# A change to a kernel

A Trainium2 kernel in raw Bass. Each change is traced through the code before it is run; then its result is given, and at the end why.

## The inputs

The reference program's inputs, by name, type and shape:

~~~text
x: float32 [16, 256, 512]
ctx_2048: float32 [16, 256, 512]
L0_attn_ln_gamma: float32 [512]
L0_attn_ln_beta: float32 [512]
L0_attn_W_in: float32 [1536, 512]
L0_attn_b_in: float32 [1536]
L0_attn_short_w: float32 [1536, 3]
L0_attn_short_b: float32 [1536]
L0_attn_k: float32 [512, 1024]
L0_attn_conv_bias: float32 [512]
L0_attn_W_out: float32 [512, 512]
L0_attn_b_out: float32 [512]
L0_xattn_ssm_kernel: float32 [32, 512]
L0_xattn_D: float32 [32]
L0_ffn_w1: float32 [2048, 512]
L0_ffn_w2: float32 [512, 2048]
~~~

## The kernel

This version passes the check below. Parts that the changes do not touch are left out, as marked.

~~~python
from contextlib import ExitStack
import concourse.bass as bass
from concourse import mybir
ALU = mybir.AluOpType
ACT = mybir.ActivationFunctionType
AX_X = mybir.AxisListType.X
F32 = mybir.dt.float32
F16 = mybir.dt.float16
BF16 = mybir.dt.bfloat16
U32 = mybir.dt.uint32
P = 128
T, B, D = 16, 256, 512
DC = D // P
E = 3 * D
EC = E // P
F = 2048
FC = F // P
TAPS = 3
WRAP = 2 * T
G8 = P // T
GROUPS = D // G8
HALF = B // P
# ... lines 23 to 28 stand in the diff
QMAX = 127.0
TINY = 1e-30
# ... lines 31 to 37 stand in the diff
    X1, V, X0 = range(3)
    PARTS = 4
    with ExitStack() as ctx:
        def sb(name, shape, dt=F32):
            return ctx.enter_context(nc.sbuf_tensor(name, shape, dt))
        def ps(name, shape, dt=F32):
            return ctx.enter_context(nc.psum_tensor(name, shape, dt))
        def sem(name):
            return ctx.enter_context(nc.semaphore(name))
        x_quad = sb("x_quad", [P, 2, QUAD, D])
# ... lines 48 to 79 left out
        part_raw = [view(x_quad[:, :, :, :], 0, (1, F)), view(x_quad[:, :, :, :], F, (1, F)),
                    *[view(w[name][:, :, :].bitcast(F32), 0, (1, F)) for name in ("w_hi", "w_lo")], view(u[:, :, :], 0, (1, F)),
                    *[view(conv_all[:, :, :, :], n * F, (1, F)) for n in range(3)]]
        part_q = [view(v_ct[:, :, :].bitcast(BF16), n * F, (1, F)) for n in range(2)]
        squares = v_tok[:, :]
        slot_bank = [ps(f"slot_bank{i}", [P, 2, 512]) for i in range(2)]
        turn_bank = [ps(f"turn_bank{i}", [P, 4, P]) for i in range(4)]
# ... lines 87 to 102 left out
        ch_full = sem("ch_full")
# ... lines 104 to 121 left out
        consts_made = sem("consts_made")
# ... lines 123 to 125 left out
        ssm_stored = sem("ssm_stored")
# ... lines 127 to 140 left out
        part_loaded = [sem(f"part_loaded{i}") for i in range(2 * PARTS)]
        squared = sem("squared")
        total_made = sem("total_made")
        summed = sem("summed")
        mean_made = sem("mean_made")
# ... lines 146 to 148 left out
        rounded = sem("rounded")
        ternary = sem("ternary")
        part_turned = sem("part_turned")
# ... lines 152 to 161 stand in the diff
        WOUT_AT = 2
        def raw_w_in(e):
            return view(x_quad[:, :, :, :], e * D, (1, D)) if e < 2 * QUAD else res[:, e - 2 * QUAD, :]
        FIRST_TURNS = KINDS + DC * NQ + DC + KINDS
        def w_bank(e):
            return turn_bank[e % 4 if e < KINDS else (DC * NQ + DC + e) % 4 if e < 2 * KINDS else e % KINDS]
        def x_bank(n):
            return turn_bank[(KINDS + n) % 4 if n < DC * NQ else n % 4]
        def wout_bank(j):
            return turn_bank[(KINDS + DC * NQ + j) % 4]
# ... lines 172 to 179 left out
        def chain_counts(hf, cc, piece):
            return ((hf * DC + cc) * 4 + piece) * 4
        def pieces_after(s):
            return [(cc, piece) for cc in range(DC) for piece in range(4) if 6 * cc + 5 + piece - (cc == DC - 1) == s]
        with nc.Block() as block:
            @block.sync
            def _(sp):
# ... lines 187 to 248 left out
                sp.dma_start(dram["k_scratch"].rearrange("(n p) l -> p n l", p=P), k_circle).then_inc(k_stored, 16)
                sp.wait_ge(ssm_ready, 1)
                sp.dma_start(dram["ssm_scratch"], ssm_pad).then_inc(ssm_stored, 16)
                def fill_blocks(first, count):
                    kd = dram["k_scratch"]
                    for c in range(G8):
                        sp.dma_start(w["block_diag"][c * T:(c + 1) * T, first:first + count, c * T:(c + 1) * T],
                                     bass.AP(kd.tensor, (first * G8 + c) * WRAP, [[1, T], [G8 * WRAP, count], [1, T]])).then_inc(bd_filled, 16)
# ... lines 257 to 267 left out
                for hf in range(HALF):
                    if hf + 1 < HALF:
                        load_quad(NQ + 2)
                        load_quad(NQ + 3)
# ... lines 272 to 277 stand in the diff
                            load_res(R + 2)
# ... lines 279 to 285 stand in the diff
                    hf, q = divmod(Q, NQ)
                    done = hf * DC
# ... lines 288 to 295 left out
                def turn_quad(Q):
                    for dc in range(DC):
# ... lines 298 to 306 left out
                        for t in range(QUAD):
                            last = nc.tensor.transpose(x_bank(n)[:, t, :],
                                                       quad_buf(Q)[:, t, dc * P:(dc + 1) * P], w["ident"][:, :])
                        last.then_inc(x_turned, 1)
# ... lines 311 to 352 left out
                                last = nc.tensor.transpose(out, conv[V][:, T - 1 - j, :], w["ident"][:, :])
                            elif piece == 1:
                                last = nc.tensor.transpose(out, v_tok[:, j * P:(j + 1) * P], w["ident"][:, :])
                            elif piece == 2:
                                last = nc.tensor.matmul(out, v_ct[:, j, :], w["block_diag"][:, T * cc + j, :], start=True, stop=True)
                            else:
                                last = nc.tensor.transpose(out, view(v_tok[:, :], j, (T, P)), w["ident"][:, :])
                        last.then_inc(ch_full, 1)
                def out_step(R):
# ... lines 362 to 370 left out
                    for cc in range(DC):
                        last = nc.tensor.matmul(slot_bank[R // 2 % 2][:, R % 2, :], y[:, cc, t, :], w["wout_t"][:, cc, :],
                                                start=(cc == 0), stop=(cc == DC - 1))
                    last.then_inc(out_full, 1)
                def turn_w_in(cc):
                    for k in range(KINDS):
# ... lines 377 to 382 left out
                        for dc in range(DC):
                            last = nc.tensor.transpose(w_bank(e)[:, dc, :], raw_w_in(e)[:, dc * P:(dc + 1) * P], w["ident"][:, :])
                        last.then_inc(w_turned, 1)
                def turn_w_out():
                    pe.wait_ge(wout_loaded, 16)
                    for j in range(DC):
                        pe.wait_ge(*turn_read(KINDS + DC * NQ + j - 4))
                        for dc in range(DC):
                            last = nc.tensor.transpose(wout_bank(j)[:, dc, :], wout_raw[:, j, dc * P:(dc + 1) * P], w["ident"][:, :])
                        last.then_inc(wout_turned, 1)
                def sum_matrix(m):
                    pe.wait_ge(total_made, m + 1)
                    if m == 0:
                        pe.wait_ge(consts_made, 2)
                        pe.wait_ge(y_done, 4 * HALF * DC)
                    else:
                        pe.wait_ge(part_done, 1)
                    nc.tensor.matmul(turn_bank[0][:, 0, m:m + 1], ones[:, :], total[:, m:m + 1], start=True, stop=True).then_inc(summed, 1)
                def turn_part(i):
                    pe.wait_ge(ternary, i + 1)
                    for hh in range(2):
                        if i >= 2:
                            pe.wait_ge(part_done, 2 * (i - 2) + hh + 1)
                        if i in (0, 2) and hh == 0:
                            pe.wait_ge(mean_made, i // 2 + 1)
                        out = turn_bank[2 * (i % 2) + hh][:, :, :].rearrange("p a b -> p (a b)").bitcast(BF16)
                        for j in range(FC // 2):
                            src = part_q[i % 2][:, (hh * FC // 2 + j) * P:(hh * FC // 2 + j + 1) * P]
                            last = nc.tensor.transpose(out[:, j * P:(j + 1) * P], src, w["ident16"][:, :])
                        last.then_inc(part_turned, 1)
# ... lines 413 to 416 left out
                for hf in range(HALF):
# ... lines 418 to 437 left out
                    more = hf + 1 < HALF
# ... lines 439 to 442 left out
                    chain_piece(hf, DC - 1, 2, [(x_lo_done, DC * (nxt + 1))] if more else ())
                    if more:
                        turn_quad(nxt + QUAD_AT["C"])
                    chain_piece(hf, DC - 1, 3, [(x_lo_done, DC * (nxt + 2))] if more else ())
                    for t in range(T):
                        out_step(hf * T + t)
                        if not more and t in RMS_AT:
                            sum_matrix(RMS_AT[t])
                        if not more and t in PART_AT:
# ... lines 452 to 457 stand in the diff
                    q = Q % NQ
                    for dc in range(DC):
                        n = DC * Q + dc
                        act.wait_ge(x_turned, n + 1)
                        nc.scalar.copy(x_hi[:, dc, q * 512:(q + 1) * 512], x_bank(n)[:, :, :].rearrange("p t b -> p (t b)")).then_inc(x_hi_done, 1)
                def slot(hf, s):
# ... lines 464 to 467 left out
                    src = slot_bank[n % 2][:, :, :].rearrange("p q n -> p (q n)")
# ... lines 469 to 471 left out
                    if n == 4:
                        act.wait_ge(k_stored, 16)
                        act.wait_ge(ssm_stored, 16)
# ... lines 475 to 477 left out
                    nc.scalar.activation(u[:, TAPS - 1 + t0:TAPS - 1 + t0 + T // 2, :].rearrange("p t b -> p (t b)"), src, ACT.Identity,
                                         scale=w["unscale"][:, e:e + 1], bias=w["bias"][:, e:e + 1]).then_inc(u_done, 1)
# ... lines 480 to 488 left out
                def chain_piece(hf, cc, piece):
# ... lines 490 to 492 left out
                    for k in range(4):
                        n = first + k
                        act.wait_ge(ch_full, n + 1)
                        bank = turn_bank[n % 4]
                        if piece == 0:
                            out = view(v_tok[:, :], 4 * k, (T, P), (1, 4))
                            nc.scalar.copy(out, bank[:, :, :].rearrange("p t c -> p c t")).then_inc(ch_copied, 1)
                        elif piece == 1:
                            nc.scalar.copy(v_ct[:, 4 * k:4 * k + 4, :], bank[:, :, :]).then_inc(ch_copied, 1)
                        else:
                            nc.scalar.copy(v_tok[:, k * 512:(k + 1) * 512], bank[:, :, :].rearrange("p g c -> p (g c)")).then_inc(ch_copied, 1)
# ... lines 504 to 507 left out
                def copy_w_in(i):
                    for e in range(i * KINDS, (i + 1) * KINDS):
                        act.wait_ge(w_turned, e + 1)
                        nc.scalar.copy(w["w_hi"][:, :, e * P:(e + 1) * P], w_bank(e)[:, :, :]).then_inc(w_hi_done, 1)
                def copy_w_out():
                    for j in range(DC):
                        act.wait_ge(wout_turned, j + 1)
                        nc.scalar.copy(w["wout_t"][:, :, j * P:(j + 1) * P], wout_bank(j)[:, :, :]).then_inc(wout_done, 1)
                def square(i):
                    act.wait_ge(part_loaded[i], 16)
                    if i == 0:
                        act.wait_ge(ch_full, 16 * HALF * DC)
# ... lines 520 to 525 stand in the diff
                        bank = turn_bank[2 * (i % 2) + hh][:, :, :].rearrange("p a b -> p (a b)").bitcast(BF16)
                        if i < PARTS:
                            out = view(w["w1_t"], (4 * i + 2 * hh) * P, (P, 2), (F, DC), (1, P))
                        else:
                            out = view(w["w2_t"], hh * (FC // 2) * D + (i - PARTS) * P, (D, FC // 2), (1, P))
                        src = view(bank, 0, (DC * P, 2), (P, DC), (1, P)) if i < PARTS else view(bank, 0, (P, FC // 2), (1, P))
                        nc.scalar.copy(out, src).then_inc(part_done, 1)
# ... lines 533 to 536 left out
                for hf in range(HALF):
                    for s in range(NSLOT):
                        slot(hf, s)
                        if hf == 0:
# ... lines 541 to 547 left out
                            if s in TURN_AT:
                                copy_w_in(TURN_AT[s])
                        for cc, piece in pieces_after(s):
                            chain_piece(hf, cc, piece)
                    if hf + 1 < HALF:
                        split_hi(NQ * (hf + 1) + QUAD_AT["T2"])
                    chain_piece(hf, DC - 1, 2)
                    if hf + 1 < HALF:
                        for q in ("C", 3, 9):
# ... lines 557 to 564 stand in the diff
                    dve.wait_ge(x_loaded[Q], 16)
                    for t in range(QUAD):
                        nc.vector.bn_stats(stats[:, Q, t, :], quad_buf(Q)[:, t, :]).then_inc(x_stats, 1)
                    for t in range(QUAD):
                        dve.wait_ge(x_stats, QUAD * Q + t + 1)
                        nc.vector.bn_aggr(meanvar[:, Q, t, :], stats[:, Q, t, :]).then_inc(x_agg, 1)
                def norm_quad(Q):
                    dve.wait_ge(x_rstd, Q + 1)
                    for t in range(QUAD):
                        x = quad_buf(Q)[:, t, :]
                        last = nc.vector.tensor_scalar(x, x, meanvar[:, Q, t, 0:1], rstd[:, Q, t:t + 1], ALU.subtract, ALU.mult)
                    last.then_inc(x_normed, 1)
                def split_lo(Q):
                    q = Q % NQ
                    for dc in range(DC):
                        n = DC * Q + dc
                        dve.wait_ge(x_hi_done, n + 1)
                        cols = slice(q * 512, (q + 1) * 512)
                        nc.vector.tensor_tensor(x_lo[:, dc, cols], x_bank(n)[:, :, :].rearrange("p t b -> p (t b)"), x_hi[:, dc, cols], ALU.subtract).then_inc(x_lo_done, 1)
# ... lines 584 to 636 left out
                def measure_w_in(i):
                    part = slice(i * KINDS, (i + 1) * KINDS)
                    for e in range(i * KINDS, (i + 1) * KINDS):
                        dve.wait_ge(times_gamma, e + 1)
                        last = nc.vector.tensor_reduce(row_max[:, e:e + 1], raw_w_in(e), AX_X, ALU.max, apply_absolute_value=True)
# ... lines 642 to 649 left out
                    link(nc.vector.tensor_tensor(w["bias"][:, part], w["bias"][:, part], b_in_col[:, part], ALU.add))
                    nc.vector.tensor_tensor(w["tap_scale"][:, part], w["unscale"][:, part], w["taps"][:, part, TAPS - 1], ALU.mult)
                    link(nc.vector.tensor_tensor(w["tap_bias"][:, part], w["bias"][:, part], w["taps"][:, part, TAPS - 1], ALU.mult))
                    nc.vector.tensor_tensor(w["tap_bias"][:, part], w["tap_bias"][:, part], short_b_col[:, part], ALU.add).then_inc(taps_ready, 1)
# ... lines 654 to 658 left out
                def long_kernels():
                    dve.wait_ge(k_loaded, 32)
                    dve.wait_ge(pads_made, 2)
                    nc.vector.tensor_copy(k_circle[:, :, 0:T - 1], k_raw[:, :, T + 1:WRAP])
                    link(nc.vector.tensor_copy(k_circle[:, :, T - 1:WRAP - 1], k_raw[:, :, 0:T]))
# ... lines 664 to 688 stand in the diff
                measure_w_in(0)
                norm_quad(0)
                norm_quad_stats(1)
                split_w_lo(0)
                split_lo(0)
# ... lines 694 to 711 stand in the diff
                            if s in MEASURE_AT:
                                measure_w_in(MEASURE_AT[s])
                            if s in TURN_AT:
                                split_w_lo(TURN_AT[s])
# ... lines 716 to 718 left out
                        if more and s in (12, 18):
                            norm_quad_stats(nxt + s // 6 - 2)
                        elif more and s in (15, 21):
                            norm_quad(nxt + s // 6 - 2)
                    if more:
                        split_lo(nxt)
                        split_lo(nxt + 1)
                    make_y(hf, DC - 1)
                    for t in range(T):
                        R = hf * T + t
                        if more and t + 2 in (3, 9):
                            norm_quad_stats(nxt + QUAD_AT[t + 2])
                        elif more and t + 1 in (3, 9):
                            norm_quad(nxt + QUAD_AT[t + 1])
# ... lines 733 to 742 stand in the diff
            @block.gpsimd
            def _(pool):
                def quad_rstd(Q):
                    pool.wait_ge(x_agg, QUAD * (Q + 1))
                    nc.gpsimd.tensor_scalar(rstd[:, Q, :], meanvar[:, Q, :, 1], EPS, None, ALU.add).then_inc(x_rstd0, 1)
                    pool.wait_ge(x_rstd0, Q + 1)
                    nc.gpsimd.tensor_tensor(rstd[:, Q, :], rstd[:, Q, :], w["neg_half"][:, 0:QUAD], ALU.pow).then_inc(x_rstd, 1)
                def res_rstd_of(R):
# ... lines 751 to 754 left out
                    nc.gpsimd.tensor_scalar(r_rstd[:, i:i + 1], r_meanvar[:, i, 1:2], EPS, None, ALU.add).then_inc(res_rstd0, 1)
# ... lines 756 to 761 left out
                nc.gpsimd.memset(w["ident"][:, :], 0.0).then_inc(ident_made, 1)
# ... lines 763 to 765 left out
                nc.gpsimd.memset(w["neg_half"][:, :], -0.5).then_inc(consts_made, 1)
# ... lines 767 to 781 left out
                for hf in range(HALF):
                    more = hf + 1 < HALF
# ... lines 784 to 787 left out
                    for t in range(T):
# ... lines 789 to 791 left out
                        if not more and t in RMS_AT:
                            m = RMS_AT[t]
                            pool.wait_ge(mean_made, m + 1)
                            nc.gpsimd.tensor_tensor(rms[:, m:m + 1], rms[:, m:m + 1], w["neg_half"][:, 0:1], ALU.pow).then_inc(rms_made, 1)
class Head:
    def __init__(self, c, r=None):
        self.c, self.r = c, r
        self.buf = c % 2
    def back(self, d):
        return Head(self.c - d, self.r)
    def exists(self):
        return self.r is not None or 0 <= self.c < H
    def count(self, per, j):
        v = per * self.c + j
        assert v >= 0
        return v if self.r is None else self.r * (2 * per) + v
    def loads(self):
        v = 16 * (self.c // 2 + 1)
# ... lines 810 to 819 stand in the diff
            return ctx.enter_context(nc.sbuf_tensor(name, shape, dt))
        def ps(name, shape, dt=F32):
# ... lines 822 to 833 stand in the diff
        z_dn = sb("z_dn", [P, 2, T, 4, HD])
        up2 = sb("up2", [P, T, 2 * PLANE])
        up1 = sb("up1", [P, T, PLANE])
        dn2 = sb("dn2", [P, T, 2 * HD])
        dn1 = sb("dn1", [P, T, HD])
        att = sb("att", [P, 2, LB, T * HD])
        x2 = sb("x2", [P, 2, D])
# ... lines 841 to 860 left out
        o = sb("o", [P, 2, D])
# ... lines 862 to 864 left out
        conv_bank = [ps(f"conv_bank{i}", [P, 2, 512]) for i in range(2)]
        back_bank = ps("back_bank", [P, 512])
# ... lines 867 to 881 stand in the diff
        z_zeroed = sem("z_zeroed")
        eps_made = sem("eps_made")
# ... lines 884 to 912 left out
        def steps(engine, body):
# ... lines 914 to 916 left out
            if LOOP:
                with engine.Fori(0, PAIRED) as r:
                    body(Head(FIRST, r))
                    body(Head(FIRST + 1, r))
            else:
                for n in range(FIRST, FIRST + 2 * PAIRED):
                    body(Head(n))
            for n in range(FIRST + 2 * PAIRED, H + 2):
                body(Head(n))
        with nc.Block() as block:
            @block.sync
            def _(sp):
# ... lines 929 to 947 stand in the diff
                        sp.wait_ge(a_steps, head.back(2).count(3, 1))
                    start()
                def store(head):
# ... lines 951 to 965 stand in the diff
                steps(sp, body)
                store(Head(H - 1))
                for i in range(2):
# ... lines 969 to 983 stand in the diff
                    for lb in range(LB):
                        last = nc.tensor.transpose(back_bank[:, lb * P:(lb + 1) * P], x1_tok[:, head.buf, lb * P:(lb + 1) * P], w["ident"][:, :])
                    last.then_inc(x1_turned, 1)
                def convolve(head, tb, blocks):
                    if blocks[0] == 0:
                        if tb == 0:
                            pe.wait_ge(toep_loaded[head.buf], head.loads())
                            pe.wait_ge(kv_done, head.count(1, 1))
# ... lines 992 to 995 left out
                    for sb_ in blocks:
                        for hh in range(2):
                            last = nc.tensor.matmul(view(conv_bank[tb % 2][:, hh, :], 0, (ROW64, T // 2), (1, PAIRS)),
# ... lines 999 to 1001 left out
                    if blocks[-1] == tb:
                        last.then_inc(conv_full, 1)
                def turn_back(head):
# ... lines 1005 to 1009 left out
                    for lb in range(LB):
                        last = nc.tensor.transpose(back_bank[:, lb * P:(lb + 1) * P], att[:, head.buf, lb, :], w["ident"][:, :])
                    last.then_inc(att_back, 1)
                def turn_hq(head):
                    pe.wait_ge(hq_rounded, head.count(1, 1))
                    for k, bank in enumerate((hq_bank, ff_bank)):
# ... lines 1016 to 1018 left out
                        for i in range(FC // 2):
                            fc = k * FC // 2 + i
                            last = nc.tensor.transpose(out[:, i * P:(i + 1) * P], hq[:, fc * P:(fc + 1) * P], w["ident16"][:, :])
                        last.then_inc(hq_turned, 1)
                def ffn2(head):
                    for fc in range(FC):
                        if fc % (FC // 2) == 0:
                            pe.wait_ge(hq_t_done, head.count(2, 1 + 2 * fc // FC))
                        last = nc.tensor.matmul(hq_bank[:, :], hq_t[:, fc, :], w["w2_t"][:, fc, :], start=(fc == 0), stop=(fc == FC - 1))
                    last.then_inc(ff2_full, 1)
                def turn_xq(head):
                    pe.wait_ge(xq_steps, head.count(7, 7))
                    if head.back(-2).exists():
                        pe.wait_ge(kx_done, head.back(-2).count(1, 1))
                    out = ctx_bank[:, :].bitcast(BF16)
                    for dc in range(DC):
                        last = nc.tensor.transpose(out[:, dc * P:(dc + 1) * P], xq[:, head.buf, dc * P:(dc + 1) * P], w["ident16"][:, :])
                    last.then_inc(xq_turned, 1)
                def ffn1(head):
                    pe.wait_ge(xq_t_done, head.count(1, 1))
                    for k in range(4):
                        bank = (ff_bank, back_bank)[k % 2]
                        if k >= 2:
                            pe.wait_ge(g_done, head.count(4, k - 1))
                        elif k == 1 and head.back(-2).exists():
                            pe.wait_ge(qx_done, head.back(-2).count(1, 1))
# ... lines 1045 to 1047 left out
                            pe.wait_ge(hq_t_done, head.back(1).count(2, 2))
                        for dc in range(DC):
# ... lines 1050 to 1056 stand in the diff
                        convolve(n, 1, [0, 1])
                    if n.back(1).exists():
                        turn_back(n.back(1))
                    if n.exists():
                        convolve(n, 2, [0, 1, 2])
# ... lines 1062 to 1068 stand in the diff
                        convolve(n, 3, [0, 1])
                    if n.back(1).exists():
                        turn_xq(n.back(1))
                    if n.exists():
                        convolve(n, 3, [2, 3])
                    if n.back(1).exists():
# ... lines 1075 to 1077 left out
            def _(act):
                def reverse_ctx(head):
# ... lines 1080 to 1097 stand in the diff
                        act.wait_ge(hq_turned, head.back(1).count(2, 2))
                    nc.scalar.activation(hq[:, :], hq_f[:, :], ACT.Identity, bias=w["minus_round"][:, 0:1]).then_inc(hq_rounded, 1)
                def copy_hq(head):
                    if head.c >= 1:
                        act.wait_ge(ff2_full, head.back(1).count(1, 1))
                    for k, bank in enumerate((hq_bank, ff_bank)):
                        act.wait_ge(hq_turned, head.count(2, k + 1))
                        nc.scalar.copy(hq_t[:, k * FC // 2:(k + 1) * FC // 2, :].rearrange("p f n -> p (f n)"), bank[:, :].bitcast(BF16)).then_inc(hq_t_done, 1)
                def copy_xq(head):
# ... lines 1107 to 1109 left out
                    nc.scalar.copy(xq_t[:, :, :].rearrange("p c n -> p (c n)"), ctx_bank[:, :].bitcast(BF16)[:, 0:D]).then_inc(xq_t_done, 1)
                def gelu(head):
                    if head.c >= 1:
                        act.wait_ge(hq_steps, head.back(1).count(5, 4))
                    for k in range(4):
# ... lines 1115 to 1129 stand in the diff
                        copy_xq(n.back(1))
                        gelu(n.back(1))
                steps(act, body)
            @block.vector
            def _(dve):
                def products(head):
                    dve.wait_ge(kx_done, head.count(1, 1))
                    if head.c >= 2:
                        dve.wait_ge(conv_full, head.back(2).count(4, 4))
# ... lines 1139 to 1142 left out
                    nc.vector.tensor_tensor(view(kv[:, head.buf, :, :], 4 * HD, (PAIRS, LB * T), (1, 4)),
                                            view(kx[:, :, :], 0, (W2, LB * T), (1, 4)),
                                            view(kx[:, :, :], 4, (W2, LB * T), (1, 4)), ALU.mult).then_inc(kv_done, 1)
                def times_q(head, tb):
                    b = tb % 2
                    dve.wait_ge(conv_full, head.count(4, tb + 1))
                    if tb == 0:
                        dve.wait_ge(qx_done, head.count(1, 1))
# ... lines 1151 to 1257 left out
            def _(pool):
# ... lines 1259 to 1277 left out
                def rstd(head, steps_, mv, out, half, done, used, per, j):
# ... lines 1279 to 1281 left out
                    nc.gpsimd.tensor_tensor(out[:, :], mv[:, 1:2], eps_col[:, :], ALU.add).then_inc(half, 1)
# ... lines 1283 to 1288 left out
                def body(n):
# ... lines 1290 to 1296 left out
                    if n.back(2).exists():
                        rstd(n.back(2), o_steps, o_mv, o_rstd, o_rstd0, o_rstd1, o_done, 1, 1)
                    if n.exists():
                        add_up(n, 3)
                steps(pool, body)
def build(nc, dram):
    with ExitStack() as ctx:
        def sb(name, shape, dt=F32):
            return ctx.enter_context(nc.sbuf_tensor(name, shape, dt))
# ... lines 1306 to 1326 stand in the diff
    "L0_attn_conv_bias": "conv_bias", "L0_attn_W_out": "W_out", "L0_xattn_ssm_kernel": "ssm_kernel",
    "L0_xattn_D": "ssm_D", "L0_ffn_w1": "w1", "L0_ffn_w2": "w2",
}
def kernel(**inputs):
# ... lines 1331 to 1335 left out
    arrays, dram = {}, {}
    for name, short in _INPUTS.items():
        a = _np.ascontiguousarray(inputs[name])
        arrays[f"in_{short}"] = a
        dram[short] = nc.dram_tensor(f"in_{short}", a.shape, _mybir.dt.from_np(a.dtype), kind="ExternalInput").ap()
    dram["out"] = nc.dram_tensor("out_0", (T, B, D), F32, kind="ExternalOutput").ap()
    dram["k_scratch"] = nc.dram_tensor("k_scratch", (D, WRAP), F32).ap()
    dram["ssm_scratch"] = nc.dram_tensor("ssm_scratch", (H, TOEP), F32).ap()
    dram["x1_scratch"] = nc.dram_tensor("x1_scratch", (T, B, D), F32).ap()
# ... lines 1345 to 1347 left out
~~~

## The check

Each version is built for the chip and then run in the instruction-level simulator with its race detector on. The run must end, and the outputs must be finite and agree with the reference within bounds. A version can fail by a data race, a semaphore race, a deadlock, NaN or inf, wrong values, a read of memory that it has not written, or a refusal by the build. The simulator fills memory that was never written with NaN and refuses most reads of bytes that still belong to an earlier tile.

## Change 1, to the kernel above

~~~diff
--- before.py
+++ after.py
@@ -23,6 +23,7 @@
 QUAD = 4
 NQ = T // QUAD
 H, HD, L = 32, 8, 512
+LB = L // P
 TOEP = P + L
 EPS = 1e-5
 ROUND = 12582912.0
@@ -31,7 +32,7 @@
 def view(ap, offset, *dims):
     return bass.AP(ap.tensor, ap.offset + offset, [ap.ap[0], *[list(d) for d in dims]])
 LOOP = False
-def hyena_block(nc, w, dram):
+def hyena_block(nc, w, early, dram):
     NSLOT = 2 * 3 * DC
     KINDS = EC // DC
     KIND_AT = (1, 2, 0)
@@ -152,10 +153,11 @@
         part_done = sem("part_done")
         def quad_buf(Q):
             return y[:, Q, :, :].rearrange("p t b -> p (t b)").rearrange("p (t d) -> p t d", d=D) if Q < NQ else x_quad[:, Q % 2, :, :]
-        RMS_AT = {3: 0, 8: 1}
-        ROUND_AT = {4: 0, 5: 1, 6: 2, 7: 3, 9: 4, 10: 5, 11: 6, 12: 7}
-        PART_AT = {6: 0, 7: 1, 8: 2, 9: 3, 11: 4, 12: 5, 13: 6, 14: 7}
-        TURN_AT = {3: 1, 9: 2, 15: 3}
+        TOTAL_AT = {2: 0, 5: 1}
+        RMS_AT = {3: 0, 6: 1}
+        ROUND_AT = {4 + i: i for i in range(2 * PARTS)}
+        PART_AT = {6 + i: i for i in range(2 * PARTS)}
+        TURN_AT = {3: 1, 10: 2, 16: 3}
         SUM_AT = {0: 1, 5: 2, 11: 3}
         MEASURE_AT = {1: 1, 6: 2, 12: 3}
         SCALE_AT = {2: 1, 7: 2, 13: 3}
@@ -272,6 +274,11 @@
                     else:
                         for i in range(2 * PARTS):
                             load_part(i)
+                        sp.wait_ge(ch_full, chain_counts(HALF - 1, DC - 1, 3))
+                        sp.wait_ge(ssm_stored, 16)
+                        for h in range(2):
+                            sp.dma_start(early["ctx_tok"][:, h, :], dram["ctx"][:, h * HD:(h + 1) * HD, :]).then_inc(early["ctx_loaded"][h], 16)
+                            sp.dma_start(early["toep"][:, h, :], toeplitz(dram, h)).then_inc(early["toep_loaded"][h], 16)
                     for t in range(T):
                         R = hf * T + t
                         if R + 2 < HALF * T:
@@ -279,7 +286,6 @@
                         store_res(R)
                 for i in range(4):
                     sp.wait_ge(res_stored[i], 16 * (HALF * T // 4))
-                sp.wait_ge(ssm_stored, 16)
             @block.tensor
             def _(pe):
                 def free_banks(Q):
@@ -452,6 +458,11 @@
                             turn_part(PART_AT[t])
                         if hf + 1 < HALF and t in (3, 9):
                             turn_quad(NQ * (hf + 1) + QUAD_AT[t])
+                pe.wait_ge(early["ctx_reversed"], 1)
+                pe.wait_ge(part_done, 2 * (2 * PARTS - 2) + 1)
+                for lb in range(L // P):
+                    last = nc.tensor.transpose(turn_bank[0][:, lb, :], early["ctx_rev"][:, 0, lb * P:(lb + 1) * P], w["ident"][:, :])
+                last.then_inc(early["ctx_turned"], 1)
             @block.scalar
             def _(act):
                 def split_hi(Q):
@@ -520,6 +531,11 @@
                     else:
                         act.wait_ge(squared, i)
                     nc.scalar.activation(squares, part_raw[i], ACT.Square, accum_out=sums[:, i // PARTS, i % PARTS:i % PARTS + 1]).then_inc(squared, 1)
+                def make_ternary(i):
+                    act.wait_ge(rounded, i + 1)
+                    if i >= 2:
+                        act.wait_ge(part_turned, 2 * (i - 1))
+                    nc.scalar.activation(part_q[i % 2], part_raw[i], ACT.Identity, bias=w["minus_round"][:, 0:1]).then_inc(ternary, 1)
                 def copy_part(i):
                     for hh in range(2):
                         act.wait_ge(part_turned, 2 * i + hh + 1)
@@ -557,8 +573,18 @@
                             split_hi(NQ * (hf + 1) + QUAD_AT[q])
                 for i in range(2 * PARTS):
                     square(i)
+                act.wait_ge(consts_made, 3)
+                make_ternary(0)
                 for i in range(2 * PARTS):
+                    if i + 1 < 2 * PARTS:
+                        make_ternary(i + 1)
                     copy_part(i)
+                    if i == PARTS - 1:
+                        for h in range(2):
+                            act.wait_ge(early["ctx_loaded"][h], 16)
+                            reverse_blocks(nc, early, h).then_inc(early["ctx_reversed"], 1)
+                act.wait_ge(early["ctx_turned"], 1)
+                copy_twice(nc, early["kx"], turn_bank[0][:, :, :].rearrange("p a b -> p (a b)")).then_inc(early["kx_done"], 1)
             @block.vector
             def _(dve):
                 def norm_quad_stats(Q):
@@ -664,25 +690,23 @@
                     nc.vector.tensor_tensor(k_circle[:, :, T - 1], k_circle[:, :, T - 1], conv_bias_col[:, :], ALU.add).then_inc(k_ready, 1)
                     dve.wait_ge(ssm_loaded, 32)
                     nc.vector.tensor_tensor(ssm_pad[:, P:P + 1], ssm_pad[:, P:P + 1], ssm_d_col[:, :], ALU.add).then_inc(ssm_ready, 1)
-                def mean_of(m):
+                def total_of(m):
                     dve.wait_ge(squared, PARTS * (m + 1))
                     nc.vector.tensor_reduce(total[:, m:m + 1], sums[:, m, :], AX_X, ALU.add).then_inc(total_made, 1)
+                def mean_of(m):
                     dve.wait_ge(summed, m + 1)
                     nc.vector.tensor_scalar(rms[:, m:m + 1], turn_bank[0][:, 0, m:m + 1], 1.0 / (F * D), EPS, ALU.mult, ALU.max).then_inc(mean_made, 1)
                     dve.wait_ge(rms_made, m + 1)
                     nc.vector.reciprocal(w["inv_rms"][:, m:m + 1], rms[:, m:m + 1]).then_inc(inv_made, 1)
-                def make_ternary(i):
+                def round_part(i):
                     m = i // PARTS
                     if i % PARTS == 0:
                         dve.wait_ge(rms_made, m + 1)
                     dve.wait_ge(part_loaded[i], 16)
+                    dve.wait_ge(squared, i + 1)
                     nc.vector.tensor_scalar(part_raw[i], part_raw[i], rms[:, m:m + 1], 1.0, ALU.mult, ALU.min).then_inc(clipped, 1)
                     dve.wait_ge(clipped, i + 1)
                     nc.vector.tensor_scalar(part_raw[i], part_raw[i], -1.0, ROUND, ALU.max, ALU.add).then_inc(rounded, 1)
-                    dve.wait_ge(rounded, i + 1)
-                    if i >= 2:
-                        dve.wait_ge(part_turned, 2 * (i - 1))
-                    nc.vector.tensor_scalar(part_q[i % 2], part_raw[i], -ROUND, None, ALU.add).then_inc(ternary, 1)
                 nc.vector.memset(u[:, 0:TAPS - 1, :], 0.0).then_inc(u_zeroed, 1)
                 sum_beta(0)
                 norm_quad_stats(0)
@@ -694,18 +718,19 @@
                 norm_quad(1)
                 norm_quad_stats(2)
                 split_lo(1)
+                norm_quad_stats(3)
                 norm_quad(2)
-                norm_quad_stats(3)
                 norm_quad(3)
                 for hf in range(HALF):
                     more = hf + 1 < HALF
                     nxt = NQ * (hf + 1)
                     for s in range(NSLOT):
+                        if hf == 0 and s == 0:
+                            split_lo(2)
+                            split_lo(3)
                         slot(hf, s)
                         if hf == 0:
                             if s == 0:
-                                split_lo(2)
-                                split_lo(3)
                                 long_kernels()
                             if s in SUM_AT:
                                 sum_beta(SUM_AT[s])
@@ -733,10 +758,12 @@
                         res_stat(R)
                         if t >= 1:
                             res_norm(R - 1)
+                        if not more and t in TOTAL_AT:
+                            total_of(TOTAL_AT[t])
                         if not more and t in RMS_AT:
                             mean_of(RMS_AT[t])
                         if not more and t in ROUND_AT:
-                            make_ternary(ROUND_AT[t])
+                            round_part(ROUND_AT[t])
                         if more and t in (3, 9):
                             split_lo(nxt + QUAD_AT[t])
                     res_norm(hf * T + T - 1)
@@ -810,10 +837,17 @@
         return v if self.r is None else self.r * 16 + v
     def index(self, engine):
         return self.c if self.r is None else engine.snap(self.r * 2 + self.c)
-def heads_block(nc, w, dram):
+def toeplitz(dram, h):
+    src = dram["ssm_scratch"]
+    return bass.AP(src.tensor, h * TOEP + 1, [[1, P], [1, L]])
+def reverse_blocks(nc, early, buf):
+    ctx, rev = (early[name][:, buf, :].rearrange("p (n l) -> p n l", l=P) for name in ("ctx_tok", "ctx_rev"))
+    return nc.scalar.copy(rev, ctx[:, :, ::-1])
+def copy_twice(nc, out, bank):
+    return nc.scalar.copy(out.rearrange("p n (r i) -> p n r i", r=2), view(bank, 0, (HD, LB * T), (0, 2), (1, HD)))
+def heads_block(nc, w, early, dram):
     PAIRS = 36
     ROW64 = 64
-    LB = L // P
     PLANE = 12
     with ExitStack() as ctx:
         def sb(name, shape, dt=F32):
@@ -822,12 +856,10 @@
             return ctx.enter_context(nc.psum_tensor(name, shape, dt))
         def sem(name):
             return ctx.enter_context(nc.semaphore(name))
-        ctx_tok = sb("ctx_tok", [P, 2, L])
-        ctx_rev = sb("ctx_rev", [P, 2, L])
+        ctx_tok, toep, kx = early["ctx_tok"], early["toep"], early["kx"]
+        ctx_rev = early["ctx_rev"]
         x1_tok = sb("x1_tok", [P, 2, L])
         x1_res = sb("x1_res", [P, 2, L])
-        toep = sb("toep", [P, 2, L])
-        kx = sb("kx", [P, LB * T, 2 * HD])
         qx = sb("qx", [P, 2, LB * T, 2 * HD])
         kv = sb("kv", [P, 2, LB * T, PAIRS])
         z_up = sb("z_up", [P, 2, T, 4 * PLANE])
@@ -867,15 +899,12 @@
         ctx_bank = ps("ctx_bank", [P, 512])
         hq_bank = ps("hq_bank", [P, 512])
         ff_bank = ps("ff_bank", [P, 512])
-        ctx_loaded = [sem(f"ctx_loaded{i}") for i in range(2)]
+        ctx_loaded, toep_loaded = early["ctx_loaded"], early["toep_loaded"]
         x1_loaded = [sem(f"x1_loaded{i}") for i in range(2)]
         x1r_loaded = [sem(f"x1r_loaded{i}") for i in range(2)]
-        toep_loaded = [sem(f"toep_loaded{i}") for i in range(2)]
         stored = [sem(f"stored{i}") for i in range(2)]
-        ctx_reversed = sem("ctx_reversed")
-        ctx_turned = sem("ctx_turned")
+        ctx_reversed, ctx_turned, kx_done = (early[name] for name in ("ctx_reversed", "ctx_turned", "kx_done"))
         x1_turned = sem("x1_turned")
-        kx_done = sem("kx_done")
         qx_done = sem("qx_done")
         kv_done = sem("kv_done")
         conv_full = sem("conv_full")
@@ -929,19 +958,19 @@
                 def load(name, tile, head, loaded):
                     src = rows(name, head, sp)
                     return lambda: sp.dma_start(tile[:, head.buf, :], src).then_inc(loaded[head.buf], 16)
-                def load_tokens(head):
-                    for name, tile, loaded, turned in (("ctx", ctx_tok, ctx_loaded, ctx_reversed), ("x1_scratch", x1_tok, x1_loaded, x1_turned)):
-                        start = load(name, tile, head, loaded)
-                        if head.c >= 2:
-                            sp.wait_ge(turned, head.back(2).count(1, 1))
-                        start()
+                def load_ctx(head):
+                    start = load("ctx", ctx_tok, head, ctx_loaded)
+                    sp.wait_ge(ctx_reversed, head.back(2).count(1, 1))
+                    start()
+                def load_x1(head):
+                    start = load("x1_scratch", x1_tok, head, x1_loaded)
+                    if head.c >= 2:
+                        sp.wait_ge(x1_turned, head.back(2).count(1, 1))
+                    start()
                 def load_toep(head):
-                    src = dram["ssm_scratch"]
-                    offset = head.index(sp) * TOEP + 1
-                    ap = bass.AP(src.tensor, offset, [[1, P], [1, L]])
-                    if head.c >= 2:
-                        sp.wait_ge(conv_full, head.back(2).count(4, 4))
-                    sp.dma_start(toep[:, head.buf, :], ap).then_inc(toep_loaded[head.buf], 16)
+                    src = toeplitz(dram, head.index(sp))
+                    sp.wait_ge(conv_full, head.back(2).count(4, 4))
+                    sp.dma_start(toep[:, head.buf, :], src).then_inc(toep_loaded[head.buf], 16)
                 def load_residual(head):
                     start = load("x1_scratch", x1_res, head, x1r_loaded)
                     if head.c >= 2:
@@ -951,15 +980,15 @@
                     dst = rows("out", head, sp)
                     sp.wait_ge(o_done, head.count(1, 1))
                     sp.dma_start(dst, o[:, head.buf, :]).then_inc(stored[head.buf], 16)
-                load_tokens(Head(0))
-                load_toep(Head(0))
-                load_tokens(Head(1))
+                load_x1(Head(0))
+                load_x1(Head(1))
                 def body(n):
                     if n.back(-2).exists():
-                        load_tokens(n.back(-2))
+                        load_ctx(n.back(-2))
+                        load_x1(n.back(-2))
                     if n.exists():
                         load_residual(n)
-                    if n.back(-1).exists():
+                    if n.c >= 1 and n.back(-1).exists():
                         load_toep(n.back(-1))
                     if n.back(3).exists():
                         store(n.back(3))
@@ -969,15 +998,15 @@
                     sp.wait_ge(stored[i], 16 * (H // 2))
             @block.tensor
             def _(pe):
-                def turn_tokens(head):
+                def turn_ctx(head):
                     pe.wait_ge(ctx_reversed, head.count(1, 1))
-                    if head.c >= 1:
-                        pe.wait_ge(kx_done, head.back(1).count(1, 1))
+                    pe.wait_ge(kx_done, head.back(1).count(1, 1))
                     if head.c >= 3:
                         pe.wait_ge(xq_t_done, head.back(3).count(1, 1))
                     for lb in range(LB):
                         last = nc.tensor.transpose(ctx_bank[:, lb * P:(lb + 1) * P], ctx_rev[:, head.buf, lb * P:(lb + 1) * P], w["ident"][:, :])
                     last.then_inc(ctx_turned, 1)
+                def turn_x1(head):
                     pe.wait_ge(x1_loaded[head.buf], head.loads())
                     if head.c >= 2:
                         pe.wait_ge(a_steps, head.back(2).count(3, 1))
@@ -1050,7 +1079,7 @@
                             last = nc.tensor.matmul(bank[:, :], xq_t[:, dc, :], w["w1_t"][:, dc, k * 512:(k + 1) * 512],
                                                     start=(dc == 0), stop=(dc == DC - 1))
                         last.then_inc(ff1_full, 1)
-                turn_tokens(Head(0))
+                turn_x1(Head(0))
                 def body(n):
                     if n.exists():
                         convolve(n, 0, [0])
@@ -1062,7 +1091,8 @@
                     if n.back(2).exists():
                         turn_hq(n.back(2))
                     if n.back(-1).exists():
-                        turn_tokens(n.back(-1))
+                        turn_ctx(n.back(-1))
+                        turn_x1(n.back(-1))
                     if n.back(2).exists():
                         ffn2(n.back(2))
                     if n.exists():
@@ -1080,18 +1110,16 @@
                     act.wait_ge(ctx_loaded[head.buf], head.loads())
                     if head.c >= 2:
                         act.wait_ge(ctx_turned, head.back(2).count(1, 1))
-                    nc.scalar.copy(ctx_rev[:, head.buf, :].rearrange("p (b l) -> p b l", b=LB),
-                                   view(ctx_tok[:, head.buf, :], P - 1, (P, LB), (-1, P))).then_inc(ctx_reversed, 1)
-                def copy_tokens(head):
+                    reverse_blocks(nc, early, head.buf).then_inc(ctx_reversed, 1)
+                def copy_ctx(head):
                     act.wait_ge(ctx_turned, head.count(1, 1))
-                    if head.c >= 1:
-                        act.wait_ge(kv_done, head.back(1).count(1, 1))
-                    twice = ((HD, LB * T), (0, 2), (1, HD))
-                    nc.scalar.copy(kx[:, :, :].rearrange("p n (r i) -> p n r i", r=2), view(ctx_bank[:, :], 0, *twice)).then_inc(kx_done, 1)
+                    act.wait_ge(kv_done, head.back(1).count(1, 1))
+                    copy_twice(nc, kx, ctx_bank[:, :]).then_inc(kx_done, 1)
+                def copy_x1(head):
                     act.wait_ge(x1_turned, head.count(1, 1))
                     if head.c >= 2:
                         act.wait_ge(z_done, head.back(2).count(4, 4))
-                    nc.scalar.copy(qx[:, head.buf, :, :].rearrange("p n (r i) -> p n r i", r=2), view(back_bank[:, :], 0, *twice)).then_inc(qx_done, 1)
+                    copy_twice(nc, qx[:, head.buf, :, :], back_bank[:, :]).then_inc(qx_done, 1)
                 def round_hq(head):
                     act.wait_ge(hq_steps, head.count(5, 4))
                     if head.c >= 1:
@@ -1115,15 +1143,14 @@
                         act.wait_ge(ff1_full, head.count(4, k + 1))
                         nc.scalar.activation(g[:, k * 512:(k + 1) * 512], (ff_bank, back_bank)[k % 2][:, :], ACT.Gelu,
                                              scale=x_unscale[:, head.buf:head.buf + 1]).then_inc(g_done, 1)
-                reverse_ctx(Head(0))
-                copy_tokens(Head(0))
-                reverse_ctx(Head(1))
+                copy_x1(Head(0))
                 def body(n):
                     if n.back(2).exists():
                         round_hq(n.back(2))
                         copy_hq(n.back(2))
                     if n.back(-1).exists():
-                        copy_tokens(n.back(-1))
+                        copy_ctx(n.back(-1))
+                        copy_x1(n.back(-1))
                     if n.back(-2).exists():
                         reverse_ctx(n.back(-2))
                     if n.back(1).exists():
@@ -1306,21 +1333,32 @@
         w = {
             "ident": sb("ident", [P, P]), "ident16": sb("ident16", [P, P], BF16), "neg_half": sb("neg_half", [P, QUAD]),
             "inv_rms": sb("inv_rms", [P, 2]), "minus_round": sb("minus_round", [P, 1]),
+            "block_diag": sb("block_diag", [P, GROUPS, P]),
             "x_hi": sb("x_hi", [P, DC, T * P], F16), "x_lo": sb("x_lo", [P, DC, T * P], F16),
         }
         w["w1_t"] = w["x_hi"][:, :, :].bitcast(BF16)
         w["w2_t"] = w["x_lo"][:, :, :].bitcast(BF16).rearrange("p c (k e) -> p (c k) e", e=D)
+        early = {name: view(w["block_diag"][:, :, :], n * 2 * L, *dims) for n, (name, dims) in enumerate((
+            ("ctx_tok", ((L, 2), (1, L))),
+            ("ctx_rev", ((L, 2), (1, L))),
+            ("toep", ((L, 2), (1, L))),
+            ("kx", ((2 * HD, LB * T), (1, 2 * HD))),
+        ))}
+        for name in ("ctx_reversed", "ctx_turned", "kx_done"):
+            early[name] = ctx.enter_context(nc.semaphore(name))
+        for name in ("ctx_loaded", "toep_loaded"):
+            early[name] = [ctx.enter_context(nc.semaphore(f"{name}{i}")) for i in range(2)]
         with ExitStack() as first:
             def sb_first(name, shape, dt=F32):
                 return first.enter_context(nc.sbuf_tensor(name, shape, dt))
             w.update({
                 "w_hi": sb_first("w_hi", [P, DC, E], F16), "w_lo": sb_first("w_lo", [P, DC, E], F16),
-                "wout_t": sb_first("wout_t", [P, DC, D]), "block_diag": sb_first("block_diag", [P, GROUPS, P]),
+                "wout_t": sb_first("wout_t", [P, DC, D]),
                 "taps": sb_first("taps", [P, EC, TAPS]), "bias": sb_first("bias", [P, EC]), "unscale": sb_first("unscale", [P, EC]),
                 "tap_scale": sb_first("tap_scale", [P, EC]), "tap_bias": sb_first("tap_bias", [P, EC]),
             })
-            hyena_block(nc, w, dram)
-        heads_block(nc, w, dram)
+            hyena_block(nc, w, early, dram)
+        heads_block(nc, w, early, dram)
 _INPUTS = {
     "x": "x", "ctx_2048": "ctx", "L0_attn_ln_gamma": "ln_gamma", "L0_attn_ln_beta": "ln_beta", "L0_attn_W_in": "W_in",
     "L0_attn_b_in": "b_in", "L0_attn_short_w": "short_w", "L0_attn_short_b": "short_b", "L0_attn_k": "k",
~~~

### Trace

**Step 1. Hunks in order.**
- Constants: `LB = 4` becomes global; `hyena_block` gains `early`.
- Schedules: new `TOTAL_AT {2:0, 5:1}`; `RMS_AT` goes from `{3:0, 8:1}` to `{3:0, 6:1}`. `ROUND_AT` becomes 4..11, `PART_AT` becomes 6..13, and `TURN_AT` moves to 3, 10, 16.
- SP: after the part loads come waits on `ch_full` and `ssm_stored`, then four loads into `early`. The tail wait on `ssm_stored` goes.
- PE tail: head 0's context is transposed into `turn_bank[0]`.
- ACT: `make_ternary` moves here, followed by early reversals and the early `kx` copy.
- DVE: `total_of` is split from `mean_of`; `round_part` gains a `squared` wait; stats of quad 3 and `split_lo(2)`, `split_lo(3)` move earlier.
- Helpers: `toeplitz`, `reverse_blocks`, `copy_twice`.
- Heads: four tiles and seven semaphores now come from `early`; load, turn and copy functions are split by source.
- `build`: `block_diag` outlives the first block, and `early` is four views of it.

**Step 2. Views of `block_diag`.** It holds 64 * 128 = 8192 floats per partition. The views start at 0, 1024, 2048 and 3072, each 1024 floats long (2 * 512 three times, then 64 * 16). They end at 4096 and do not overlap. The heads block grows by 32 - 16 = 16 KiB. Its visible large tiles (`kv` 18 KiB, `qx` 8 KiB, `z_up` 6 KiB and the rest) plus `x_hi`, `x_lo` and `block_diag` at 64 KiB stay well short of 208 KiB, as far as printed shapes show.

**Step 3. Do the early loads overwrite `block_diag` while PE reads it?** SP waits for `chain_counts(1, 3, 3)` = ((4 + 3) * 4 + 3) * 4 = 124. Each piece adds 4 to `ch_full`, so 124 is reached by the fourth `last.then_inc(ch_full, 1)` of piece 2 of the last `cc`, the piece with `w["block_diag"]` as operand. The Trainium skill (tensor engine) states that matmuls complete in program order, so all those reads are over. For the `ssm_scratch` source, `sp.wait_ge(ssm_stored, 16)` waits for the full DMA increment.

**Step 4. Early semaphore counts.** `ctx_loaded[h]` and `toep_loaded[h]` each reach 16, and `loads()` for heads 0 and 1 asks for 16. `ctx_reversed` reaches 2; `turn_ctx(Head(1))` asks for 2. `ctx_turned` and `kx_done` reach 1; `reverse_ctx(Head(2))` asks for `ctx_turned` 1, and `turn_ctx(Head(1))` for `kx_done` 1. `load_toep` starts at head 2 in body 1, with `conv_full` 4. These numbers agree.

**Step 5. PE tail bank.** The last user of bank 0 is part 6, `hh` 0, copied out by increment number 2 * 6 + 1 = 13. The new wait is 2 * (8 - 2) + 1 = 13, so this transpose does not meet a copy of bank 0.

**Step 6. ACT order for ternary parts.** `make_ternary(0)`, then for i = 0: `make_ternary(1)`, `copy_part(0)`. For i = 1: `make_ternary(2)` waits `part_turned` 2, meaning part 0 turned, then `copy_part(1)`. For i = 6: `make_ternary(7)` waits `part_turned` 12, parts 0 to 5. PE's `turn_part(5)` needs `part_done` up to 2 * 3 + 2 = 8, given by `copy_part(3)`, already past. This pipeline alone has no cycle.

**Step 7. DVE schedule.** `total_of(0)` is at t = 2 and `mean_of(0)` at t = 3. `total_of(1)` is at t = 5, `mean_of(1)` at t = 6. `round_part(0)` at t = 4 follows `mean_of(0)`, and `round_part(4)` at t = 8 follows `mean_of(1)`. `mean_of(1)` blocks on `dve.wait_ge(summed, 2)`, which needs `sum_matrix(1)`.

**Step 8. When can PE issue `sum_matrix(1)`?** For m = 1 the unchanged body has `pe.wait_ge(total_made, 2)` and then `pe.wait_ge(part_done, 1)`. In the old schedule, `turn_part(0)` came at t = 6 and `sum_matrix(1)` at t = 8, so a part had been turned first. In the new one both fall at t = 6. The PE loop runs `out_step`, then `if not more and t in RMS_AT: sum_matrix(RMS_AT[t])`, then `if not more and t in PART_AT:` with `turn_part(PART_AT[t])`. Hence at t = 6 `sum_matrix(1)` precedes `turn_part(0)`.

**Step 9. Who could raise `part_done` to 1?** The printed incrementer is `nc.scalar.copy(out, src).then_inc(part_done, 1)` in `copy_part`. Its first trip waits `act.wait_ge(part_turned, 2 * i + hh + 1)`, that is `part_turned` 1. That count comes only from `last.then_inc(part_turned, 1)` in `turn_part(0)`, behind the blocked wait on PE's own queue.
The cycle is: PE waits for `part_done` 1; ACT in `copy_part(0)` waits for `part_turned` 1; PE has not issued `turn_part(0)`.
DVE also stays on `summed` 2, Pool on `mean_made` 2. ACT's `make_ternary(0)` and `(1)` may proceed since `round_part(0)` and `(1)` run at t = 4 and 5, but neither increments `part_done`.

**Step 10. Can anything satisfy the wait earlier?** At t = 3 only `sum_matrix(0)` runs, taking the other branch. PE's t = 0..5 contains no `turn_part`, since the smallest key of `PART_AT` is 6. The block is reached on every schedule.

**Step 11. Remaining places.** `split_lo(2)` before `slot(0, 0)` depends on `split_hi` calls of ACT whose positions are left out. `norm_quad_stats(3)` before `norm_quad(2)` touches different quads. `reverse_blocks` with `[:, :, ::-1]` gives the same reversed blocks as the former view with step -1. `copy_twice` keeps the old patterns.

**Step 12. Weighing.** Aliasing, space and early counts close on printed lines. The move of key 8 to 6 in `RMS_AT`, with `part_done` 1 still awaited, makes a certain cycle between PE and ACT at t = 6 of the second half. The forecast is that the run stops there before any output of the heads block.

Verdict before the run: it deadlocks (chance of passing: 3 in 100).

### Result

The version deadlocked.

~~~text
DeadlockException: Deadlock detected!
simulate(): machine quiescent with 14 timeline(s) still parked — deadlock:
  Core 0: PE waits for ACT, ACT waits for PE.
  Core 0: PE is stuck at I-2511 (Matmult, kernel.py:406): part_done (Sem195) is 0 and must be >= 1. ACT I-3243 (TensorCopy, kernel.py:548) would add 1, but ACT is stuck at it; 15 more instructions would add to it.
  Core 0: ACT is stuck at I-3243 (TensorCopy, kernel.py:548): part_turned (Sem194) is 0 and must be >= 1. PE I-2521 (Matmult, kernel.py:417) would add 1, but comes 9 instructions after I-2511, where PE is stuck; 15 more instructions would add to it.
  Core 0: DVE is stuck at I-4174 (TensorScalarPtr, kernel.py:698): summed (Sem187) is 1 and must be >= 2. PE I-2511 (Matmult, kernel.py:406) would add 1, but PE is stuck at it.
  Core 0: SP is stuck at I-227 (DMACopy, kernel.py:203): res_normed (Sem143) is 2
~~~

## Trying a fix

Steps 8 and 9 found it: I-2511 is `sum_matrix(1)`, awaiting `part_done` 1, nine instructions before I-2521, the `part_turned` increment ACT I-3243 needs. The SP line is cut. Key 7 puts `turn_part(0)` first; dropping the wait would also require changing `turn_part`'s `mean_made` guard.

~~~diff
--- before.py
+++ after.py
@@ -155,5 +155,5 @@
             return y[:, Q, :, :].rearrange("p t b -> p (t b)").rearrange("p (t d) -> p t d", d=D) if Q < NQ else x_quad[:, Q % 2, :, :]
         TOTAL_AT = {2: 0, 5: 1}
-        RMS_AT = {3: 0, 6: 1}
+        RMS_AT = {3: 0, 7: 1}
         ROUND_AT = {4 + i: i for i in range(2 * PARTS)}
         PART_AT = {6 + i: i for i in range(2 * PARTS)}
~~~

At t = 6 `turn_part(0)` now runs, fed by `round_part(0)` and `round_part(1)` from t = 4 and 5, so `copy_part(0)` can raise `part_done` before t = 7. `mean_of(1)` then precedes `round_part(4)` and `turn_part(2)`, both at t = 8, and bank 0 stays guarded. Counts and space are unchanged. The remaining risk is a fault in the early loads or the heads block, whose waits are partly left out and which the deadlock hid. Chance of passing: 80 in 100.

The patched version passed the check.

The pass confirms that key 7 breaks the cycle, and that the early loads and the heads block fail nothing once the run gets that far; the patched version was not run on a chip. It cures the fault, as the order itself changes. It gives up one place of the move from key 8 to 6. The guards in `sum_matrix` and `turn_part` are another place to mend.

## Why change 1 failed

An engine takes its instructions in order (TensorE may only pull weight loads ahead), so a wait cannot be met by a count that depends on an instruction behind it on the same queue. The cycle comes from the order of the PE loop body: with key 6 the sum, which awaits `part_done` 1, comes before `turn_part(0)` at the same t. Before the change, key 8 in `RMS_AT` put the sum after `turn_part(0)`, and its wait on `part_done` kept the matmul out of `turn_bank[0]` until ACT had copied the half of that part that lies in this bank.

A chip would hang too (not run): the Trainium skill on debugging hangs lists unsatisfiable semaphore waits as a cause.

The trace in hindsight. Steps 8 and 9 decided it and hold; the message bears them out. Recounting gives 124 for `ch_full`, 13 for `part_done` at the PE tail and 12 for `make_ternary(7)`, as written. Step 11 left the early `split_lo(2)` open on left-out lines. The stop in the second half shows that the first-half schedule, with its moved `split_lo` calls, did not block; the patched version, which keeps those calls, passes with them.

To carry over. When a schedule table moves a step ahead of another on one in-order engine queue, check that no wait in the moved step needs a count whose producer depends on the step now behind it. Then check who guards the shared PSUM bank in the new order.
